# A change to a kernel

A Trainium2 kernel in Tile for eight cores. Each change is traced through the code before it is run; then its result is given, and at the end why.

## The reference

~~~python
import numpy as np
import jax
import jax.numpy as jnp
def _softmax(x, axis=-1):
    return jax.nn.softmax(x, axis=axis)
def _gelu(x):
    return jax.nn.gelu(x, approximate=True)
def _silu(x):
    return jax.nn.silu(x)
def _sigmoid(x):
    return jax.nn.sigmoid(x)
def _layernorm(x, axis=-1, eps=1e-05):
    m = jnp.mean(x, axis=axis, keepdims=True)
    v = jnp.var(x, axis=axis, keepdims=True)
    return (x - m) / jnp.sqrt(v + eps)
def _scatter_add(tgt, idx, src, axis=0):
    return tgt.at[idx].add(src)
def _segment_sum(src, seg, n):
    return jax.ops.segment_sum(src, seg, n)
kernel_name = 'mk_seq_postln_d1_jaxref_r4_96a1fb'
def setup_float32(seed: int=0):
    np.random.seed(seed)
    _w = jnp.asarray
    def _L0_attn_setup():
        import jax, jax.numpy as jnp
        import numpy as np
        B, T, D, H = (4, 512, 256, 16)
        HD = D // H
        NEG = -np.finfo(np.float32).max
        key = jax.random.key(0)
        ks = jax.random.split(key, 9)
        s = 1.0 / np.sqrt(D)
        return {'x': jax.random.normal(ks[0], (B, T, D), jnp.float32), 'wq': jax.random.normal(ks[1], (D, D), jnp.float32) * s, 'bq': jax.random.normal(ks[2], (D,), jnp.float32) * 0.02, 'wk': jax.random.normal(ks[3], (D, D), jnp.float32) * s, 'bk': jax.random.normal(ks[4], (D,), jnp.float32) * 0.02, 'wv': jax.random.normal(ks[5], (D, D), jnp.float32) * s, 'bv': jax.random.normal(ks[6], (D,), jnp.float32) * 0.02, 'wo': jax.random.normal(ks[7], (D, D), jnp.float32) * s, 'bo': jax.random.normal(ks[8], (D,), jnp.float32) * 0.02}
    _L0_attn_in = _L0_attn_setup()
    def _L0_ffn_setup():
        import jax, jax.numpy as jnp
        import numpy as np
        D_MODEL = 256
        D_FF = 1024
        NUM_EXPERTS = 8
        B, N = (16, 256)
        key = jax.random.key(0)
        ks = jax.random.split(key, 7)
        s_in = 1.0 / np.sqrt(D_MODEL)
        s_ff = 1.0 / np.sqrt(D_FF)
        return {'x': jax.random.normal(ks[0], (B, N, D_MODEL), dtype=jnp.float32), 'Wr': jax.random.uniform(ks[1], (D_MODEL, NUM_EXPERTS), jnp.float32, -s_in, s_in), 'br': jax.random.uniform(ks[2], (NUM_EXPERTS,), jnp.float32, -s_in, s_in), 'W1': jax.random.uniform(ks[3], (NUM_EXPERTS, D_MODEL, D_FF), jnp.float32, -s_in, s_in), 'b1': jax.random.uniform(ks[4], (NUM_EXPERTS, D_FF), jnp.float32, -s_in, s_in), 'W2': jax.random.uniform(ks[5], (NUM_EXPERTS, D_FF, D_MODEL), jnp.float32, -s_ff, s_ff), 'b2': jax.random.uniform(ks[6], (NUM_EXPERTS, D_MODEL), jnp.float32, -s_ff, s_ff)}
    _L0_ffn_in = _L0_ffn_setup()
    _d = {'L0_attn_x': _L0_attn_in['x'], 'L0_attn_wq': _L0_attn_in['wq'], 'L0_attn_bq': _L0_attn_in['bq'], 'L0_attn_wk': _L0_attn_in['wk'], 'L0_attn_bk': _L0_attn_in['bk'], 'L0_attn_wv': _L0_attn_in['wv'], 'L0_attn_bv': _L0_attn_in['bv'], 'L0_attn_wo': _L0_attn_in['wo'], 'L0_attn_bo': _L0_attn_in['bo'], 'L0_ffn_Wr': _L0_ffn_in['Wr'], 'L0_ffn_br': _L0_ffn_in['br'], 'L0_ffn_W1': _L0_ffn_in['W1'], 'L0_ffn_b1': _L0_ffn_in['b1'], 'L0_ffn_W2': _L0_ffn_in['W2'], 'L0_ffn_b2': _L0_ffn_in['b2']}
    _x0 = _d['L0_attn_x']
    _d['L0_attn_x'] = jax.random.normal(jax.random.fold_in(jax.random.key(0), 1), (4, 1024, 256), dtype=_x0.dtype)
    del _x0
    return _d
def reference_float32(L0_attn_x, L0_attn_wq, L0_attn_bq, L0_attn_wk, L0_attn_bk, L0_attn_wv, L0_attn_bv, L0_attn_wo, L0_attn_bo, L0_ffn_Wr, L0_ffn_br, L0_ffn_W1, L0_ffn_b1, L0_ffn_W2, L0_ffn_b2):
    def _L0_attn_ref(x, wq, bq, wk, bk, wv, bv, wo, bo):
        import jax, jax.numpy as jnp
        import numpy as np
        B, T, D, H = (4, 512, 256, 16)
        HD = D // H
        NEG = -np.finfo(np.float32).max
        b, t, d = x.shape
        def proj(w, bias):
            y = x @ w + bias
            return y.reshape(b, t, H, HD).transpose(0, 2, 1, 3)
        q = proj(wq, bq)
        k = proj(wk, bk)
        v = proj(wv, bv)
        scale = 1.0 / np.sqrt(HD).astype(np.float32)
        scores = jnp.einsum('bhqd,bhkd->bhqk', q, k) * scale
        mask = jnp.triu(jnp.full((t, t), NEG, jnp.float32), k=1)
        attn = jax.nn.softmax(scores + mask, axis=-1)
        out = jnp.einsum('bhqk,bhkd->bhqd', attn, v)
        out = out.transpose(0, 2, 1, 3).reshape(b, t, d)
        return out @ wo + bo
    def _L0_ffn_ref(x, Wr, br, W1, b1, W2, b2):
        import jax, jax.numpy as jnp
        import numpy as np
        D_MODEL = 256
        D_FF = 1024
        NUM_EXPERTS = 8
        B, N = (16, 256)
        scores = jnp.einsum('bh,he->be', x.mean(axis=1), Wr) + br
        top1 = jnp.argmax(scores, axis=-1)
        w1 = W1[top1]
        c1 = b1[top1]
        w2 = W2[top1]
        c2 = b2[top1]
        h = jax.nn.relu(jnp.einsum('bnh,bhf->bnf', x, w1) + c1[:, None, :])
        out = jnp.einsum('bnf,bfh->bnh', h, w2) + c2[:, None, :]
        return out
    x = L0_attn_x
    x = _layernorm(x + _L0_attn_ref(x, L0_attn_wq, L0_attn_bq, L0_attn_wk, L0_attn_bk, L0_attn_wv, L0_attn_bv, L0_attn_wo, L0_attn_bo), axis=-1)
    x = _layernorm(x + _L0_ffn_ref(x, L0_ffn_Wr, L0_ffn_br, L0_ffn_W1, L0_ffn_b1, L0_ffn_W2, L0_ffn_b2), axis=-1)
    return x
_drawn_inputs = setup_float32
def setup_float32(seed=0):
    import zlib
    import numpy as np
    out = dict(_drawn_inputs(seed))
    spreads = {}
    factors = {'L0_attn_bq': 8.0,
     'L0_attn_bk': 64.0,
     'L0_attn_bo': 2.962,
     'L0_ffn_b1': 4.001,
     'L0_ffn_b2': 3.171,
     'L0_attn_bv': 2.737}
    for name, (base, spread) in spreads.items():
        noise = np.random.default_rng([zlib.crc32(name.encode()), seed]).standard_normal(out[name].shape)
        drawn = base * np.exp(spread * noise) if base else spread * noise
        out[name] = jnp.asarray(drawn.astype(out[name].dtype))
    for name, factor in factors.items():
        out[name] = (out[name] * factor).astype(out[name].dtype)
    return out
def setup_inputs():
    return {k: jnp.asarray(v).astype(jnp.bfloat16) for k, v in setup_float32(0).items()}
def reference(**inputs):
    out = reference_float32(**{k: v.astype(jnp.float32) for k, v in inputs.items()})
    return jax.tree.map(lambda v: v.astype(jnp.bfloat16), out)
~~~

## The kernel

This version passes the check below.

~~~python
import concourse.bass as bass
from concourse import mybir
from concourse.libnrt import get_dma_mask_from_physical, logical_to_physical_core_id, PhysicalAddress
from concourse.masks import make_identity
BF = mybir.dt.bfloat16
F32 = mybir.dt.float32
I32 = mybir.dt.int32
U32 = mybir.dt.uint32
ACT = mybir.ActivationFunctionType
ALU = mybir.AluOpType
ET = mybir.EngineType
EPS = 1e-5
GROUP = [list(range(8))]
def input_shard_spec():
    return {"L0_attn_x": (("core_a", "core_b"), None, None)}
def _route(arm, target):
    rp = logical_to_physical_core_id(target, arm.node_id_4)
    pa = PhysicalAddress.from_phys(rp, arm.node_id_4)
    return pa, get_dma_mask_from_physical(arm.pa.phys, rp)
def kernel(tc, ins, outs):
    nc = tc.nc
    out = outs[0]
    V, S, G, PE = nc.vector, nc.scalar, nc.gpsimd, nc.tensor
    x = ins["L0_attn_x"]
    with tc.sbuf_pool(name="sb", bufs=1) as sb, tc.sbuf_pool(name="wk", bufs=2) as wk, \
            tc.psum_pool(name="ps", bufs=1) as ps:
        xn = sb.tile([128, 8, 256], BF, name="xn")
        wq = sb.tile([128, 2, 256], BF, name="wq")
        wkk = sb.tile([128, 2, 256], BF, name="wkk")
        wv = sb.tile([128, 2, 256], BF, name="wv")
        wo = sb.tile([128, 2, 256], BF, name="wo")
        brow = sb.tile([6, 128], BF, name="brow")
        b1row = sb.tile([64, 128], BF, name="b1row")
        bo = sb.tile([1, 256], BF, name="bo")
        b2 = sb.tile([1, 8, 256], BF, name="b2")
        br = sb.tile([1, 8], BF, name="br")
        wr = sb.tile([128, 2, 8], BF, name="wr")
        xo = sb.tile([128, 4, 256], BF, name="xo")
        w1 = sb.tile([128, 8, 2, 1024], BF, name="w1")
        w2 = sb.tile([128, 8, 8, 256], BF, name="w2")
        xv = x[0].rearrange("(n p) d -> p n d", p=128)
        def wview(nm):
            return ins[nm].rearrange("(k p) f -> p k f", p=128)
        nc.sync.dma_start(out=xn[:, 0:2], in_=xv[:, 0:2])
        S.dma_start(out=wkk[:], in_=wview("L0_attn_wk"))
        S.dma_start(out=wq[:], in_=wview("L0_attn_wq"))
        for i, nm in enumerate(("L0_attn_bq", "L0_attn_bk", "L0_attn_bv")):
            G.dma_start(out=brow[2 * i:2 * i + 2, :], in_=ins[nm].rearrange("(m p) -> m p", p=128))
        nc.sync.dma_start(out=xn[:, 2:4], in_=xv[:, 2:4])
        nc.sync.dma_start(out=wv[:], in_=wview("L0_attn_wv"))
        for t in range(2, 4):
            nc.sync.dma_start(out=xn[:, 2 * t:2 * t + 2], in_=xv[:, 2 * t:2 * t + 2])
        par_sp = nc.sync.partition_id() % 2
        nc.sync.dma_start(out=wo[:], in_=wview("L0_attn_wo"))
        nc.sync.dma_start(
            out=xo[:].rearrange("p n (o d) -> p n o d", o=1),
            in_=x[0].rearrange("(n p two) d -> p n two d", p=128, two=2)[:, :, bass.ds(par_sp, 1), :])
        nc.sync.dma_start(out=bo[:], in_=ins["L0_attn_bo"].rearrange("(o f) -> o f", o=1))
        nc.sync.dma_start(out=wr[:], in_=ins["L0_ffn_Wr"].rearrange("(k p) f -> p k f", p=128))
        nc.sync.dma_start(out=br[:], in_=ins["L0_ffn_br"].rearrange("(o f) -> o f", o=1))
        nc.sync.dma_start(out=b2[:], in_=ins["L0_ffn_b2"].rearrange("(o e) f -> o e f", o=1))
        nc.sync.dma_start(out=b1row[:], in_=ins["L0_ffn_b1"].rearrange("e (f p) -> (e f) p", p=128))
        for e in range(8):
            nc.sync.dma_start(out=w1[:, e], in_=ins["L0_ffn_W1"][e].rearrange("(k p) f -> p k f", p=128))
            nc.sync.dma_start(out=w2[:, e], in_=ins["L0_ffn_W2"][e].rearrange("(k p) f -> p k f", p=128))
        ident = sb.tile([128, 128], BF, name="ident")
        V.memset(ident[:], 0.0)
        make_identity(nc, ident[:], nomemset=True)
        wz = sb.tile([128, 512], BF, name="wz")
        V.memset(wz[:], 0.0)
        warm = sb.tile([1, 1], F32, name="warm")
        V.memset(warm[:], 0.0)
        S.activation(warm[:], warm[:], ACT.Exp)
        qmask = sb.tile([128, 2], F32, name="qmask")
        V.memset(qmask[:], 1.0)
        for a in range(4):
            G.affine_select(out=qmask[32 * a:32 * a + 32, 0:1], in_=qmask[32 * a:32 * a + 32, 0:1], pattern=[[0, 1]],
                            compare_op=ALU.is_ge, fill=0.0, base=15, channel_multiplier=-1)
            G.affine_select(out=qmask[32 * a:32 * a + 32, 1:2], in_=qmask[32 * a:32 * a + 32, 1:2], pattern=[[0, 1]],
                            compare_op=ALU.is_ge, fill=0.0, base=-16, channel_multiplier=1)
        m2 = sb.tile([128, 2, 64], BF, name="m2")
        V.memset(m2[:], 1.0)
        for c in range(2):
            G.affine_select(out=m2[0:64, c], in_=m2[0:64, c], pattern=[[1, 64]], compare_op=ALU.is_ge, fill=0.0,
                            base=0, channel_multiplier=-1)
            G.affine_select(out=m2[64:128, c], in_=m2[64:128, c], pattern=[[1, 64]], compare_op=ALU.is_ge, fill=0.0,
                            base=-(1 - c), channel_multiplier=-1)
        par_g = G.partition_id() % 2
        mask = sb.tile([128, 2, 64], BF, name="mask")
        for r in range(2):
            G.tensor_copy(mask[:, r:r + 1, :], m2[:, bass.ds(par_g, 1), :])
        ones = sb.tile([128, 1], BF, name="ones")
        V.memset(ones[:], 1.0)
        onesr = sb.tile([1, 128], BF, name="onesr")
        V.memset(onesr[:], 1.0)
        epst = sb.tile([128, 1], F32, name="epst")
        V.memset(epst[:], EPS)
        NP = 4
        pbuf = []
        for i in range(NP):
            pb = sb.tile([128, 2, 2, 1024], BF, name=f"pb{i}")
            V.memset(pb[:, :, :, 0:64], 0.0)
            pbuf.append(pb)
        va = []
        for t in range(4):
            v_ = sb.tile([128, 2, 16, 17], BF, name=f"va{t}")
            V.memset(v_[:, :, :, 16:17], 1.0)
            va.append(v_)
        rc = sb.tile([1, 8], F32, name="rc")
        V.memset(rc[:], 0.0)
        ev_t = [sb.tile([128, 8, 256], BF, name=f"every{t}") for t in range(4)]
        wrf = sb.tile([128, 2, 8], F32, name="wrf")
        brh = sb.tile([1, 8], F32, name="brh")
        par_pe = PE.partition_id() % 2
        def mi(dt=F32):
            if dt == F32:
                return ps.tile([128, 512], F32, name="mi", tag="mi", bufs=1)
            return ps.tile([128, 1024], BF, name="mi", tag="mi", bufs=1)
        def sct():
            return ps.tile([128, 2, 512], F32, name="sc", tag="sc", bufs=3)
        def obank():
            return ps.tile([128, 512], F32, name="o", tag="o", bufs=1)
        bcol = sb.tile([128, 6], F32, name="bcol")
        xT = [sb.tile([128, 2, 2, 2, 64], BF, name=f"xT{t}") for t in range(4)]
        kT = [sb.tile([128, 2, 256], BF, name=f"kT{t}") for t in range(4)]
        qT = [sb.tile([128, 2, 2, 128], BF, name=f"qT{t}") for t in range(4)]
        def ch_x(t, p, split=False):
            for kt in range(2):
                for b in range(2):
                    c = (kt * 2 + b) * 128
                    PE.transpose(p[:, c:c + 128], xn[:, 2 * t + b, kt * 128:kt * 128 + 128], ident[:])
            for kt in range(2):
                src = p[:, kt * 256:kt * 256 + 256].rearrange("p (b i two) -> p b two i", b=2, two=2)
                if split and kt:
                    S.copy(xT[t][:, kt], src)
                else:
                    V.tensor_copy(xT[t][:, kt], src)
        def ch_q(t, p):
            for m in range(2):
                for kt in range(2):
                    PE.matmul(p[:, m * 128:m * 128 + 128], lhsT=wq[:, kt, m * 128:m * 128 + 128],
                              rhs=xT[t][:, kt, :, bass.ds(par_pe, 1), :].rearrange("p b o i -> p b (o i)"),
                              start=kt == 0, stop=kt == 1)
            for m in range(2):
                V.scalar_tensor_tensor(
                    qT[t][:, m], p[:, m * 128:m * 128 + 128].unsqueeze(1).to_broadcast([128, 2, 128]), bcol[:, m:m + 1],
                    qmask[:].unsqueeze(2).to_broadcast([128, 2, 128]), op0=ALU.add, op1=ALU.mult)
        def ch_k(t, p, act=False):
            for m in range(2):
                for kt in range(2):
                    PE.matmul(p[:, m * 256:m * 256 + 256], lhsT=wkk[:, kt, m * 128:m * 128 + 128],
                              rhs=xT[t][:, kt].rearrange("p b two i -> p (b two i)"), start=kt == 0, stop=kt == 1)
            if act:
                for m in range(2):
                    S.activation(kT[t][:, m], p[:, m * 256:m * 256 + 256], ACT.Identity, bias=bcol[:, 2 + m:3 + m])
            else:
                V.tensor_tensor(kT[t][:], p[:, 0:512].rearrange("p (m k) -> p m k", m=2),
                                bcol[:, 2:4].unsqueeze(2).to_broadcast([128, 2, 256]), op=ALU.add)
        def ch_v(t, p):
            for b in range(2):
                for kt in range(2):
                    PE.matmul(p[:, b * 256:b * 256 + 256], lhsT=xT[t][:, kt, b].rearrange("p two i -> p (two i)"),
                              rhs=wv[:, kt], start=kt == 0, stop=kt == 1)
            V.tensor_copy(va[t][:, :, :, 0:16], p[:, 0:512].rearrange("p (b h d) -> p b h d", b=2, h=16))
        def s_piece(dst, t, u, g, s, k):
            m, rg = u // 2, 2 * (u % 2) + g
            rows = slice(32 * rg, 32 * rg + 32)
            q = qT[t][rows, m, s, 64:128] if k == 2 * t + 1 else qT[t][rows, m, s, 0:128]
            PE.matmul(dst, lhsT=kT[k // 2][rows, m, (k % 2) * 128:(k % 2) * 128 + 128], rhs=q, start=True, stop=True,
                      tile_position=(32 * rg, 0))
        def units(t):
            d = [2 * t + 1, 2 * t]
            rest = list(range(2 * t))
            if t == 0:
                return [[(0, d), (1, d)]]
            if t == 1:
                return [[(s, d + rest)] for s in range(2)]
            if t == 2:
                return [[(0, d), (1, d)], [(0, rest)], [(1, rest)]]
            return [[(0, d + rest[:2])], [(0, rest[2:])], [(1, d + rest[:2])], [(1, rest[2:])]]
        def poff(t, k):
            return 64 if k == 2 * t + 1 else 128 if k == 2 * t else 256 + 128 * k
        def unit(t, u, pb, un):
            sp = sct()
            col = 0
            segs = []
            for s, blks in un:
                c0 = col
                for k in blks:
                    w = 64 if k == 2 * t + 1 else 128
                    for g in range(2):
                        s_piece(sp[:, g, col:col + w], t, u, g, s, k)
                    col += w
                segs.append((s, col - c0, poff(t, blks[0])))
            s, w, o = segs[0]
            n = len(segs)
            if n == 2:
                S.activation(pb[:, :, :, o:o + w], sp[:, :, 0:2 * w].rearrange("p g (s w) -> p g s w", s=2),
                             ACT.Exp, scale=0.25)
            else:
                S.activation(pb[:, :, s, o:o + w], sp[:, :, 0:w], ACT.Exp, scale=0.25)
            if un[0][1][0] == 2 * t + 1:
                tgt = pb[:, :, s:s + n, 64:192]
                V.tensor_tensor(tgt, tgt, mask[:].rearrange("p a b -> p (a b)").unsqueeze(1).unsqueeze(1)
                                .to_broadcast([128, 2, n, 128]), op=ALU.mult)
        def pv(t, u, s, pb, o):
            for g in range(2):
                h = 8 * (u // 2) + 2 * (2 * (u % 2) + g) + s
                blks = [2 * t + 1, 2 * t] + list(range(2 * t))
                for i, k in enumerate(blks):
                    off = 0 if k == 2 * t + 1 else poff(t, k)
                    PE.matmul(o[:, h, :], lhsT=pb[:, g, s, off:off + 128], rhs=va[k // 2][:, k % 2, h, :],
                              start=i == 0, stop=i == len(blks) - 1)
        bop = sb.tile([1, 256], BF, name="bop")
        bvb = sb.tile([128, 2], BF, name="bvb")
        x1 = [sb.tile([128, 256], BF, name=f"x1_{t}") for t in range(4)]
        x1T = sb.tile([128, 2, 512], BF, name="x1T")
        csum = sb.tile([128, 2, 4], F32, name="csum")
        b1T = sb.tile([128, 64], F32, name="b1T")
        def rstd_dve(var):
            nv = wk.tile([128, 1], F32, name="nv")
            V.tensor_scalar(nv[:], var, scalar1=EPS, scalar2=-0.5, op0=ALU.add, op1=ALU.mult)
            ve = wk.tile([128, 1], F32, name="ve")
            V.tensor_scalar(ve[:], var, scalar1=EPS, scalar2=None, op0=ALU.add)
            y = wk.tile([128, 1], F32, name="y")
            V.tensor_scalar(y[:].bitcast(I32), ve[:].bitcast(I32), scalar1=-0.5, scalar2=float(0x5f3759df),
                            op0=ALU.mult, op1=ALU.add)
            a = wk.tile([128, 1], F32, name="a")
            for _ in range(3):
                V.scalar_tensor_tensor(a[:], y[:], nv[:], y[:], op0=ALU.mult, op1=ALU.mult)
                V.scalar_tensor_tensor(y[:], a[:], 1.5, y[:], op0=ALU.add, op1=ALU.mult)
            return y
        def rstd_act(var):
            sd = wk.tile([128, 1], F32, name="sd")
            S.activation(sd[:], var, ACT.Sqrt, bias=epst[:])
            y = wk.tile([128, 1], F32, name="yy")
            V.reciprocal(y[:], sd[:])
            return y
        def stats(y_ps):
            st = wk.tile([128, 6], F32, name="st")
            V.bn_stats(out=st[:], in_=y_ps)
            mv = wk.tile([128, 2], F32, name="mv")
            V.bn_aggr(out=mv[:], in_=st[:])
            return mv
        def scale_shift(dst, src, mv, r):
            V.tensor_scalar(dst, src, scalar1=mv[:, 0:1], scalar2=r[:], op0=ALU.subtract, op1=ALU.mult)
        def p_bo():
            p = mi()
            for kt in range(2):
                PE.matmul(p[0:1, 0:256], lhsT=bvb[:, kt:kt + 1], rhs=wo[:, kt], start=kt == 0, stop=False)
            PE.matmul(p[0:1, 0:256], lhsT=ones[0:1, :], rhs=bo[:], start=False, stop=True)
            V.tensor_copy(bop[:], p[0:1, 0:256])
        def p_b1():
            p = mi(BF)
            PE.transpose(p[:, 0:64], b1row[:], ident[0:64, 0:64])
            V.tensor_copy(b1T[:], p[:, 0:64])
        at_ = {}
        def p_norm(t, o):
            rec = wk.tile([128, 16], F32, name="rec")
            V.reciprocal(rec[:], o[:, :, 16])
            at = wk.tile([128, 16, 16], BF, name="at")
            V.tensor_tensor(at[:], o[:, :, 0:16], rec[:].unsqueeze(2).to_broadcast([128, 16, 16]), op=ALU.mult)
            at_[t] = at
        def p_at(t):
            p = mi(BF)
            at = at_[t]
            for kt in range(2):
                PE.transpose(p[:, kt * 128:kt * 128 + 128], at[:, 8 * kt:8 * kt + 8, :].rearrange("p h d -> p (h d)"),
                             ident[:])
            aT = wk.tile([128, 2, 128], BF, name="aT")
            V.tensor_copy(aT[:].rearrange("p a b -> p (a b)"), p[:, 0:256])
            at_[t] = aT
        def p_y(t, last):
            y = mi()
            PE.matmul(y[:, 0:256], lhsT=ident[:], rhs=xo[:, t], start=True, stop=False)
            PE.matmul(y[:, 0:256], lhsT=onesr[:], rhs=bop[:], start=False, stop=False)
            for kt in range(2):
                PE.matmul(y[:, 0:256], lhsT=at_[t][:, kt], rhs=wo[:, kt], start=False, stop=kt == 1)
            if last:
                mv = stats(y[:, 0:256])
                scale_shift(x1[t][:], y[:, 0:256], mv, rstd_act(mv[:, 1:2]))
            else:
                ys = wk.tile([128, 256], F32, name="ys")
                V.tensor_copy(ys[:], y[:, 0:256])
                mv = stats(ys[:])
                scale_shift(x1[t][:], ys[:], mv, rstd_dve(mv[:, 1:2]))
        def p_c(t):
            p = mi()
            for kt in range(2):
                PE.matmul(p[:, kt:kt + 1], lhsT=x1[t][:, kt * 128:kt * 128 + 128], rhs=ones[:], start=True, stop=True)
            V.tensor_copy(csum[:, :, t], p[:, 0:2])
        def p_xt(t, last):
            p = mi(BF)
            for kt in range(2):
                PE.transpose(p[:, kt * 128:kt * 128 + 128], x1[t][:, kt * 128:kt * 128 + 128], ident[:])
            dst = x1T[:, :, t * 128:t * 128 + 128]
            src = p[:, 0:256].rearrange("p (a b) -> p a b", a=2)
            (S.copy if last else V.tensor_copy)(dst, src)
        def main(cc):
            cc.wait_entry_barrier(synchronizes=[rc[:]] + [e[:] for e in ev_t])
            with tc.manual_schedule(engines={ET.PE, ET.Activation}):
                attention()
            G.tensor_copy(wrf[:], wr[:])
            G.tensor_scalar(brh[:], br[:], scalar1=0.5, scalar2=None, op0=ALU.mult)
            router(cc)
        def attention():
            wo_ = obank()
            for _ in range(5):
                PE.matmul(wo_[:], lhsT=ident[:], rhs=wz[:], start=True, stop=True)
            A = sct()
            ch_x(0, A[:, 0].bitcast(BF), split=True)
            bp = A[:, 1].bitcast(BF)
            PE.transpose(bp[:, 0:6], brow[:], ident[0:6, 0:6])
            V.tensor_copy(bcol[:], bp[:, 0:6])
            B = sct()
            ch_q(0, B[:, 0])
            ch_k(0, B[:, 1], act=True)
            ch_x(1, mi(BF))
            C = sct()
            ch_v(0, C[:, 0])
            ob = obank()
            ch_k(1, ob)
            G.tensor_copy(bvb[:], bcol[:, 4:6])
            fill = [(0, lambda: ch_q(1, mi())), (1, lambda: ch_v(1, mi())), (2, p_bo)]
            for t, st in ((2, 4), (3, 12)):
                for j, f in enumerate((lambda p, t=t: ch_x(t, p), lambda p, t=t: ch_q(t, p), lambda p, t=t: ch_k(t, p),
                                       lambda p, t=t: ch_v(t, p))):
                    fill.append((st + j, (lambda f=f, j=j: f(mi(BF if j == 0 else F32)))))
            fill.append((26, p_b1))
            pvs = []
            n = q = 0
            for t in range(4):
                o = [None]
                for u in range(4):
                    pb = pbuf[q % NP]
                    q += 1
                    us = units(t)
                    for i, un in enumerate(us):
                        unit(t, u, pb, un)
                        ready = n + 3
                        if i == len(us) - 1 or (t == 3 and i == 1) or (t == 2 and i == 1):
                            both = t == 0
                            for s in ((0, 1) if both else (0,) if i != len(us) - 1 else (1,)):
                                pvs.append((ready, t, u, s, pb, o))
                        if t == 1 and i == 0:
                            pvs.append((ready, t, u, 0, pb, o))
                        fill.sort(key=lambda z: z[0])
                        if fill and fill[0][0] <= n:
                            fill.pop(0)[1]()
                        while pvs and pvs[0][0] <= n:
                            run_pv(pvs.pop(0), fill, n)
                        n += 1
            while fill:
                fill.pop(0)[1]()
            while pvs:
                run_pv(pvs.pop(0), None, n)
        def run_pv(item, fill, n):
            _, t, u, s, pb, o = item
            if o[0] is None:
                o[0] = obank()
            ov = o[0][:, 0:272].rearrange("p (h d) -> p h d", h=16)
            pv(t, u, s, pb, ov)
            if u == 3 and s == 1:
                if t == 3:
                    sq = sb.tile([1, 1], F32, name="sq")
                    S.activation(sq[:], pb[0:1, 0, 1, 1023:1024], ACT.Sqrt)
                p_norm(t, ov)
                if t < 3:
                    fill += [(n + 2, lambda: p_at(t)), (n + 3, lambda: p_y(t, False)), (n + 7, lambda: p_c(t)),
                             (n + 8, lambda: p_xt(t, False))]
                else:
                    p_at(3)
                    p_y(3, True)
                    p_c(3)
                    p_xt(3, True)
        def router(cc):
            rs = sb.tile([128, 2], F32, name="rs")
            V.tensor_reduce(rs[:], csum[:], axis=mybir.AxisListType.X, op=ALU.add)
            pr = obank()
            for kt in range(2):
                PE.matmul(pr[0:1, 0:8], lhsT=rs[:, kt:kt + 1], rhs=wrf[:, kt], start=kt == 0, stop=kt == 1)
            sc = sb.tile([1, 8], F32, name="scr")
            V.scalar_tensor_tensor(sc[:], pr[0:1, 0:8], 1.0 / 1024.0, brh[:], op0=ALU.mult, op1=ALU.add)
            wp = mi()
            for _ in range(10):
                PE.matmul(wp[:], lhsT=ident[:], rhs=x1T[:, 0], start=True, stop=True)
            for arm in tc.SwitchCoreId([ET.Pool], n=128):
                pa, _ = _route(arm, arm.logical ^ 1)
                cc.remote_dma(rc[:], sc[:], remote_sem=cc.sems[4], pid=pa.pnc, routing_id=pa.rid, dma_engine_mask=0x1)
            cc.wait_inc(cc.sems[4], 1, acquire=[rc[:]])
            tot = sb.tile([1, 8], F32, name="tot")
            V.tensor_add(tot[:], sc[:], rc[:])
            mx = sb.tile([1, 8], F32, name="mx")
            ix = sb.tile([1, 8], U32, name="ix")
            V.max(mx[:], tot[:])
            V.max_index(ix[:], mx[:], tot[:])
            ev = nc.values_load(ix[0:1, 0:1], engines=[ET.PE, ET.Activation, ET.DVE], min_val=0, max_val=7,
                                skip_runtime_bounds_check_because="max_index over eight scores is in 0..7")
            with tc.manual_schedule(engines={ET.PE, ET.Activation, ET.DVE}):
                ffn(cc, ev)
        def ffn(cc, ev):
            b1v = b1T[:].rearrange("p (e f) -> p e f", e=8)
            hT = [sb.tile([128, 512], BF, name=f"hT{f}") for f in range(8)]
            for f in range(8):
                if f % 2 == 0:
                    ph = sct()
                for kt in range(2):
                    PE.matmul(ph[:, f % 2], lhsT=w1[:, bass.ds(ev, 1), kt, f * 128:f * 128 + 128].rearrange("p o f -> p (o f)"),
                              rhs=x1T[:, kt], start=kt == 0, stop=kt == 1)
                if f % 2 == 0:
                    S.activation(hT[f][:], ph[:, f % 2], ACT.Relu, bias=b1v[:, bass.ds(ev, 1), f])
                else:
                    V.tensor_scalar(hT[f][:], ph[:, f % 2], scalar1=b1v[:, bass.ds(ev, 1), f], scalar2=0.0,
                                    op0=ALU.add, op1=ALU.max)
            ys = [mi()[:, 0:256], obank()[:, 0:256]] + [sct()[:, 0, 0:256] for _ in range(2)]
            for t in range(4):
                yy = ys[t]
                PE.matmul(yy, lhsT=ident[:], rhs=x1[t][:], start=True, stop=False)
                PE.matmul(yy, lhsT=onesr[:], rhs=b2[:, bass.ds(ev, 1), :].rearrange("p o f -> p (o f)"), start=False, stop=False)
                for f in range(8):
                    PE.matmul(yy, lhsT=hT[f][:, t * 128:t * 128 + 128],
                              rhs=w2[:, bass.ds(ev, 1), f, :].rearrange("p o f -> p (o f)"), start=False, stop=f == 7)
                mv = stats(yy)
                scale_shift(ev_t[t][:, 0], yy, mv, rstd_act(mv[:, 1:2]))
            for arm in tc.SwitchCoreId([ET.Pool, ET.SP], n=128):
                me = arm.logical % 8
                root = arm.logical - me
                for t in range(4):
                    if me:
                        pa, mk = _route(arm, root)
                        cc.remote_dma(ev_t[t][:, me], ev_t[t][:, 0], remote_sem=cc.sems[t], pid=pa.pnc,
                                      routing_id=pa.rid, dma_engine_mask=mk)
                    else:
                        if t == 0:
                            cc.wait_entry_barrier(synchronizes=[e[:] for e in ev_t])
                        tot_inc = 0
                        for r in range(1, 8):
                            rp = logical_to_physical_core_id(root + r, arm.node_id_4)
                            tot_inc += bin(get_dma_mask_from_physical(rp, arm.pa.phys)).count("1")
                        cc.wait_inc(cc.sems[t], tot_inc, acquire=[ev_t[t][:]])
                        nc.sync.dma_start(
                            out=out[:, 256 * t:256 * t + 256, :].rearrange("b (i two) d -> i b (two d)", two=2),
                            in_=ev_t[t][:].rearrange("p (b c) d -> p b (c d)", b=4))
        with tc.collective(replica_groups=GROUP, shared_outs=[rc[:]] + [e[:] for e in ev_t], sems=5) as cc:
            main(cc)
~~~

## The check

Each version is built for the chip and then run in the instruction-level simulator with its race detector on. The run must end, and the outputs must be finite and agree with the reference within bounds. A version can fail by a data race, a semaphore race, a deadlock, NaN or inf, wrong values, a read of memory that it has not written, or a refusal by the build. The simulator fills memory that was never written with NaN and refuses most reads of bytes that still belong to an earlier tile. Tile gives a tile its slot at its first write; tiles of one tag take their slots in the order in which the code first writes them, while other ready work may be reordered; a deadlock over slots is found when the kernel is built. The race detector takes semaphore waits and drains, with what follows from them, as order. Queue order serves between TensorE's matmuls and transposes, except in the row-tile case below; on another engine it does not order a compute instruction's write after an earlier compute instruction's read, whatever the distance. It also counts as data races, when nothing orders them, two engines on one PSUM bank and 32-partition quadrant, reads included; two matmuls from different row tiles of one tiling mode into one bank and quadrant; and two Pool instructions in which different Q7 cores both read or both write the same 16 partitions, the cores being counted from each operand's start partition. A wait on an engine's compute instruction covers its earlier compute instructions. Most reads of SBUF or PSUM bytes last written under another tensor's name are refused, padding included.

## Change 1, to the kernel above

~~~diff
--- before.py
+++ after.py
@@ -32,22 +32,23 @@
         brow = sb.tile([6, 128], BF, name="brow")
         b1row = sb.tile([64, 128], BF, name="b1row")
         bo = sb.tile([1, 256], BF, name="bo")
-        b2 = sb.tile([1, 8, 256], BF, name="b2")
+        b2 = sb.tile([128, 8, 256], BF, name="b2")
         br = sb.tile([1, 8], BF, name="br")
         wr = sb.tile([128, 2, 8], BF, name="wr")
         xo = sb.tile([128, 4, 256], BF, name="xo")
         w1 = sb.tile([128, 8, 2, 1024], BF, name="w1")
         w2 = sb.tile([128, 8, 8, 256], BF, name="w2")
+        G.memset(b2[:], 0.0)
         xv = x[0].rearrange("(n p) d -> p n d", p=128)
         def wview(nm):
             return ins[nm].rearrange("(k p) f -> p k f", p=128)
         nc.sync.dma_start(out=xn[:, 0:2], in_=xv[:, 0:2])
-        S.dma_start(out=wkk[:], in_=wview("L0_attn_wk"))
         S.dma_start(out=wq[:], in_=wview("L0_attn_wq"))
+        nc.sync.dma_start(out=wkk[:], in_=wview("L0_attn_wk"))
         for i, nm in enumerate(("L0_attn_bq", "L0_attn_bk", "L0_attn_bv")):
             G.dma_start(out=brow[2 * i:2 * i + 2, :], in_=ins[nm].rearrange("(m p) -> m p", p=128))
         nc.sync.dma_start(out=xn[:, 2:4], in_=xv[:, 2:4])
-        nc.sync.dma_start(out=wv[:], in_=wview("L0_attn_wv"))
+        S.dma_start(out=wv[:], in_=wview("L0_attn_wv"))
         for t in range(2, 4):
             nc.sync.dma_start(out=xn[:, 2 * t:2 * t + 2], in_=xv[:, 2 * t:2 * t + 2])
         par_sp = nc.sync.partition_id() % 2
@@ -58,16 +59,16 @@
         nc.sync.dma_start(out=bo[:], in_=ins["L0_attn_bo"].rearrange("(o f) -> o f", o=1))
         nc.sync.dma_start(out=wr[:], in_=ins["L0_ffn_Wr"].rearrange("(k p) f -> p k f", p=128))
         nc.sync.dma_start(out=br[:], in_=ins["L0_ffn_br"].rearrange("(o f) -> o f", o=1))
-        nc.sync.dma_start(out=b2[:], in_=ins["L0_ffn_b2"].rearrange("(o e) f -> o e f", o=1))
+        nc.sync.dma_start(out=b2[0:1], in_=ins["L0_ffn_b2"].rearrange("(o e) f -> o e f", o=1))
         nc.sync.dma_start(out=b1row[:], in_=ins["L0_ffn_b1"].rearrange("e (f p) -> (e f) p", p=128))
         for e in range(8):
             nc.sync.dma_start(out=w1[:, e], in_=ins["L0_ffn_W1"][e].rearrange("(k p) f -> p k f", p=128))
             nc.sync.dma_start(out=w2[:, e], in_=ins["L0_ffn_W2"][e].rearrange("(k p) f -> p k f", p=128))
+        wz = sb.tile([128, 512], BF, name="wz")
+        V.memset(wz[:], 0.0)
         ident = sb.tile([128, 128], BF, name="ident")
         V.memset(ident[:], 0.0)
         make_identity(nc, ident[:], nomemset=True)
-        wz = sb.tile([128, 512], BF, name="wz")
-        V.memset(wz[:], 0.0)
         warm = sb.tile([1, 1], F32, name="warm")
         V.memset(warm[:], 0.0)
         S.activation(warm[:], warm[:], ACT.Exp)
@@ -91,8 +92,9 @@
             G.tensor_copy(mask[:, r:r + 1, :], m2[:, bass.ds(par_g, 1), :])
         ones = sb.tile([128, 1], BF, name="ones")
         V.memset(ones[:], 1.0)
-        onesr = sb.tile([1, 128], BF, name="onesr")
-        V.memset(onesr[:], 1.0)
+        onesr = sb.tile([128, 128], BF, name="onesr")
+        G.memset(onesr[:], 0.0)
+        G.memset(onesr[0:1, :], 1.0)
         epst = sb.tile([128, 1], F32, name="epst")
         V.memset(epst[:], EPS)
         NP = 4
@@ -111,47 +113,51 @@
         ev_t = [sb.tile([128, 8, 256], BF, name=f"every{t}") for t in range(4)]
         wrf = sb.tile([128, 2, 8], F32, name="wrf")
         brh = sb.tile([1, 8], F32, name="brh")
+        def bank(k, dt=F32):
+            n = 512 if dt == F32 else 1024
+            return ps.tile([128, n], dt, name=f"bank{k}", tag=f"bank{k}{n}", bufs=1, offset=2048 * k)
+        def mi(dt=F32):
+            return bank(6, dt)
+        def obank():
+            return bank(7)
+        scn = [0]
+        def sct():
+            k = scn[0] % 3
+            scn[0] += 1
+            return ps.tile([128, 2, 512], F32, name=f"sc{k}", tag=f"sc{k}", bufs=1, offset=4096 * k)
+        wb = obank()
+        for _ in range(5):
+            PE.matmul(wb[:], lhsT=wz[:, 0:128], rhs=wz[:], start=True, stop=True)
         par_pe = PE.partition_id() % 2
-        def mi(dt=F32):
-            if dt == F32:
-                return ps.tile([128, 512], F32, name="mi", tag="mi", bufs=1)
-            return ps.tile([128, 1024], BF, name="mi", tag="mi", bufs=1)
-        def sct():
-            return ps.tile([128, 2, 512], F32, name="sc", tag="sc", bufs=3)
-        def obank():
-            return ps.tile([128, 512], F32, name="o", tag="o", bufs=1)
         bcol = sb.tile([128, 6], F32, name="bcol")
         xT = [sb.tile([128, 2, 2, 2, 64], BF, name=f"xT{t}") for t in range(4)]
         kT = [sb.tile([128, 2, 256], BF, name=f"kT{t}") for t in range(4)]
         qT = [sb.tile([128, 2, 2, 128], BF, name=f"qT{t}") for t in range(4)]
-        def ch_x(t, p, split=False):
+        def ch_x(t, p, act=False):
             for kt in range(2):
                 for b in range(2):
                     c = (kt * 2 + b) * 128
                     PE.transpose(p[:, c:c + 128], xn[:, 2 * t + b, kt * 128:kt * 128 + 128], ident[:])
             for kt in range(2):
                 src = p[:, kt * 256:kt * 256 + 256].rearrange("p (b i two) -> p b two i", b=2, two=2)
-                if split and kt:
-                    S.copy(xT[t][:, kt], src)
-                else:
-                    V.tensor_copy(xT[t][:, kt], src)
-        def ch_q(t, p):
-            for m in range(2):
+                (S.copy if act else V.tensor_copy)(xT[t][:, kt], src)
+        def ch_q(t, p, ms=(0, 1)):
+            for m in ms:
                 for kt in range(2):
                     PE.matmul(p[:, m * 128:m * 128 + 128], lhsT=wq[:, kt, m * 128:m * 128 + 128],
                               rhs=xT[t][:, kt, :, bass.ds(par_pe, 1), :].rearrange("p b o i -> p b (o i)"),
                               start=kt == 0, stop=kt == 1)
-            for m in range(2):
+            for m in ms:
                 V.scalar_tensor_tensor(
                     qT[t][:, m], p[:, m * 128:m * 128 + 128].unsqueeze(1).to_broadcast([128, 2, 128]), bcol[:, m:m + 1],
                     qmask[:].unsqueeze(2).to_broadcast([128, 2, 128]), op0=ALU.add, op1=ALU.mult)
-        def ch_k(t, p, act=False):
-            for m in range(2):
+        def ch_k(t, p, act=False, ms=(0, 1)):
+            for m in ms:
                 for kt in range(2):
                     PE.matmul(p[:, m * 256:m * 256 + 256], lhsT=wkk[:, kt, m * 128:m * 128 + 128],
                               rhs=xT[t][:, kt].rearrange("p b two i -> p (b two i)"), start=kt == 0, stop=kt == 1)
             if act:
-                for m in range(2):
+                for m in ms:
                     S.activation(kT[t][:, m], p[:, m * 256:m * 256 + 256], ACT.Identity, bias=bcol[:, 2 + m:3 + m])
             else:
                 V.tensor_tensor(kT[t][:], p[:, 0:512].rearrange("p (m k) -> p m k", m=2),
@@ -211,11 +217,13 @@
                     off = 0 if k == 2 * t + 1 else poff(t, k)
                     PE.matmul(o[:, h, :], lhsT=pb[:, g, s, off:off + 128], rhs=va[k // 2][:, k % 2, h, :],
                               start=i == 0, stop=i == len(blks) - 1)
-        bop = sb.tile([1, 256], BF, name="bop")
+        bop = sb.tile([128, 256], BF, name="bop")
+        G.memset(bop[:], 0.0)
         bvb = sb.tile([128, 2], BF, name="bvb")
         x1 = [sb.tile([128, 256], BF, name=f"x1_{t}") for t in range(4)]
         x1T = sb.tile([128, 2, 512], BF, name="x1T")
-        csum = sb.tile([128, 2, 4], F32, name="csum")
+        c012 = sb.tile([128, 2], F32, name="c012")
+        c3 = sb.tile([128, 2], F32, name="c3")
         b1T = sb.tile([128, 64], F32, name="b1T")
         def rstd_dve(var):
             nv = wk.tile([128, 1], F32, name="nv")
@@ -249,7 +257,7 @@
             for kt in range(2):
                 PE.matmul(p[0:1, 0:256], lhsT=bvb[:, kt:kt + 1], rhs=wo[:, kt], start=kt == 0, stop=False)
             PE.matmul(p[0:1, 0:256], lhsT=ones[0:1, :], rhs=bo[:], start=False, stop=True)
-            V.tensor_copy(bop[:], p[0:1, 0:256])
+            V.tensor_copy(bop[0:1, :], p[0:1, 0:256])
         def p_b1():
             p = mi(BF)
             PE.transpose(p[:, 0:64], b1row[:], ident[0:64, 0:64])
@@ -284,18 +292,27 @@
                 V.tensor_copy(ys[:], y[:, 0:256])
                 mv = stats(ys[:])
                 scale_shift(x1[t][:], ys[:], mv, rstd_dve(mv[:, 1:2]))
-        def p_c(t):
+        def p_cx(t, last):
             p = mi()
-            for kt in range(2):
-                PE.matmul(p[:, kt:kt + 1], lhsT=x1[t][:, kt * 128:kt * 128 + 128], rhs=ones[:], start=True, stop=True)
-            V.tensor_copy(csum[:, :, t], p[:, 0:2])
-        def p_xt(t, last):
-            p = mi(BF)
-            for kt in range(2):
-                PE.transpose(p[:, kt * 128:kt * 128 + 128], x1[t][:, kt * 128:kt * 128 + 128], ident[:])
+            pb = p[:].bitcast(BF)
+            for kt in range(2):
+                PE.matmul(p[:, 256 + kt:257 + kt], lhsT=x1[t][:, kt * 128:kt * 128 + 128], rhs=ones[:], start=True, stop=True)
+            if last:
+                V.tensor_copy(c3[:], p[:, 256:258])
+                p = bank(0, BF)
+                pb = p[:]
+            for kt in range(2):
+                PE.transpose(pb[:, kt * 128:kt * 128 + 128], x1[t][:, kt * 128:kt * 128 + 128], ident[:])
             dst = x1T[:, :, t * 128:t * 128 + 128]
-            src = p[:, 0:256].rearrange("p (a b) -> p a b", a=2)
-            (S.copy if last else V.tensor_copy)(dst, src)
+            src = pb[:, 0:256].rearrange("p (a b) -> p a b", a=2)
+            if last:
+                S.copy(dst, src)
+                return
+            V.tensor_copy(dst, src)
+            if t == 0:
+                V.tensor_copy(c012[:], p[:, 256:258])
+            else:
+                V.tensor_tensor(c012[:], c012[:], p[:, 256:258], op=ALU.add)
         def main(cc):
             cc.wait_entry_barrier(synchronizes=[rc[:]] + [e[:] for e in ev_t])
             with tc.manual_schedule(engines={ET.PE, ET.Activation}):
@@ -304,29 +321,46 @@
             G.tensor_scalar(brh[:], br[:], scalar1=0.5, scalar2=None, op0=ALU.mult)
             router(cc)
         def attention():
-            wo_ = obank()
-            for _ in range(5):
-                PE.matmul(wo_[:], lhsT=ident[:], rhs=wz[:], start=True, stop=True)
-            A = sct()
-            ch_x(0, A[:, 0].bitcast(BF), split=True)
-            bp = A[:, 1].bitcast(BF)
-            PE.transpose(bp[:, 0:6], brow[:], ident[0:6, 0:6])
-            V.tensor_copy(bcol[:], bp[:, 0:6])
-            B = sct()
-            ch_q(0, B[:, 0])
-            ch_k(0, B[:, 1], act=True)
-            ch_x(1, mi(BF))
-            C = sct()
-            ch_v(0, C[:, 0])
-            ob = obank()
-            ch_k(1, ob)
+            b0, b1, b2_, b3, b4, b5 = bank(0, BF), bank(1, BF), bank(2, BF), bank(3, BF), bank(4), bank(5)
+            for kt, p in ((0, b0), (1, b1)):
+                for b in range(2):
+                    PE.transpose(p[:, b * 128:b * 128 + 128], xn[:, b, kt * 128:kt * 128 + 128], ident[:])
+                src = p[:, 0:256].rearrange("p (b i two) -> p b two i", b=2, two=2)
+                (S.copy if kt else V.tensor_copy)(xT[0][:, kt], src)
+            PE.transpose(b2_[:, 0:6], brow[:], ident[0:6, 0:6])
+            V.tensor_copy(bcol[:], b2_[:, 0:6])
+            ch_x(1, b3, act=True)
+            ch_q(0, b4, (0,))
+            ch_k(0, b5, True, (0,))
+            g6, g7 = mi(), obank()
+            ch_q(0, g6, (1,))
+            ch_k(0, g7, True, (1,))
             G.tensor_copy(bvb[:], bcol[:, 4:6])
-            fill = [(0, lambda: ch_q(1, mi())), (1, lambda: ch_v(1, mi())), (2, p_bo)]
-            for t, st in ((2, 4), (3, 12)):
-                for j, f in enumerate((lambda p, t=t: ch_x(t, p), lambda p, t=t: ch_q(t, p), lambda p, t=t: ch_k(t, p),
-                                       lambda p, t=t: ch_v(t, p))):
-                    fill.append((st + j, (lambda f=f, j=j: f(mi(BF if j == 0 else F32)))))
-            fill.append((26, p_b1))
+            def extra(n):
+                if n == 0:
+                    ch_q(1, bank(4))
+                    ch_k(1, bank(5))
+                if n == 1:
+                    ch_v(0, mi())
+                    ch_v(1, obank())
+            fill = {}
+            def at(n, f):
+                while n in fill:
+                    n += 1
+                fill[n] = f
+            def chunk_at(t, steps):
+                fs = (lambda: ch_x(t, mi(BF)), lambda: ch_q(t, mi()), lambda: ch_k(t, mi()), lambda: ch_v(t, mi()))
+                for st, f in zip(steps, fs):
+                    at(st, f)
+            chunk_at(2, (3, 5, 7, 9))
+            chunk_at(3, (11, 13, 15, 17))
+            at(6, p_bo)
+            at(36, p_b1)
+            post_at = {0: (12, 14, 19), 1: (16, 18, 23), 2: (28, 30, 34)}
+            for t, (a_, y_, c_) in post_at.items():
+                at(a_, lambda t=t: p_at(t))
+                at(y_, lambda t=t: p_y(t, False))
+                at(c_, lambda t=t: p_cx(t, False))
             pvs = []
             n = q = 0
             for t in range(4):
@@ -337,24 +371,19 @@
                     us = units(t)
                     for i, un in enumerate(us):
                         unit(t, u, pb, un)
-                        ready = n + 3
-                        if i == len(us) - 1 or (t == 3 and i == 1) or (t == 2 and i == 1):
-                            both = t == 0
-                            for s in ((0, 1) if both else (0,) if i != len(us) - 1 else (1,)):
-                                pvs.append((ready, t, u, s, pb, o))
-                        if t == 1 and i == 0:
-                            pvs.append((ready, t, u, 0, pb, o))
-                        fill.sort(key=lambda z: z[0])
-                        if fill and fill[0][0] <= n:
-                            fill.pop(0)[1]()
+                        extra(n)
+                        done = {0: ((0, 1),), 1: ((0,), (1,)), 2: ((), (0,), (1,)), 3: ((), (0,), (), (1,))}[t][i]
+                        for s in done:
+                            pvs.append((n + 3, t, u, s, pb, o))
+                        if n in fill:
+                            fill.pop(n)()
                         while pvs and pvs[0][0] <= n:
-                            run_pv(pvs.pop(0), fill, n)
+                            run_pv(pvs.pop(0))
                         n += 1
-            while fill:
-                fill.pop(0)[1]()
+            assert not fill, fill
             while pvs:
-                run_pv(pvs.pop(0), None, n)
-        def run_pv(item, fill, n):
+                run_pv(pvs.pop(0))
+        def run_pv(item):
             _, t, u, s, pb, o = item
             if o[0] is None:
                 o[0] = obank()
@@ -365,23 +394,18 @@
                     sq = sb.tile([1, 1], F32, name="sq")
                     S.activation(sq[:], pb[0:1, 0, 1, 1023:1024], ACT.Sqrt)
                 p_norm(t, ov)
-                if t < 3:
-                    fill += [(n + 2, lambda: p_at(t)), (n + 3, lambda: p_y(t, False)), (n + 7, lambda: p_c(t)),
-                             (n + 8, lambda: p_xt(t, False))]
-                else:
+                if t == 3:
                     p_at(3)
                     p_y(3, True)
-                    p_c(3)
-                    p_xt(3, True)
+                    p_cx(3, True)
         def router(cc):
-            rs = sb.tile([128, 2], F32, name="rs")
-            V.tensor_reduce(rs[:], csum[:], axis=mybir.AxisListType.X, op=ALU.add)
-            pr = obank()
-            for kt in range(2):
-                PE.matmul(pr[0:1, 0:8], lhsT=rs[:, kt:kt + 1], rhs=wrf[:, kt], start=kt == 0, stop=kt == 1)
+            pr = bank(1)
+            for i, c in enumerate((c012, c3)):
+                for kt in range(2):
+                    PE.matmul(pr[0:1, 0:8], lhsT=c[:, kt:kt + 1], rhs=wrf[:, kt], start=i + kt == 0, stop=i + kt == 2)
             sc = sb.tile([1, 8], F32, name="scr")
             V.scalar_tensor_tensor(sc[:], pr[0:1, 0:8], 1.0 / 1024.0, brh[:], op0=ALU.mult, op1=ALU.add)
-            wp = mi()
+            wp = bank(2)
             for _ in range(10):
                 PE.matmul(wp[:], lhsT=ident[:], rhs=x1T[:, 0], start=True, stop=True)
             for arm in tc.SwitchCoreId([ET.Pool], n=128):
@@ -402,21 +426,22 @@
             b1v = b1T[:].rearrange("p (e f) -> p e f", e=8)
             hT = [sb.tile([128, 512], BF, name=f"hT{f}") for f in range(8)]
             for f in range(8):
-                if f % 2 == 0:
-                    ph = sct()
+                ph = bank(f % 4)
                 for kt in range(2):
-                    PE.matmul(ph[:, f % 2], lhsT=w1[:, bass.ds(ev, 1), kt, f * 128:f * 128 + 128].rearrange("p o f -> p (o f)"),
+                    PE.matmul(ph[:], lhsT=w1[:, bass.ds(ev, 1), kt, f * 128:f * 128 + 128].rearrange("p o f -> p (o f)"),
                               rhs=x1T[:, kt], start=kt == 0, stop=kt == 1)
                 if f % 2 == 0:
-                    S.activation(hT[f][:], ph[:, f % 2], ACT.Relu, bias=b1v[:, bass.ds(ev, 1), f])
+                    S.activation(hT[f][:], ph[:], ACT.Relu, bias=b1v[:, bass.ds(ev, 1), f])
                 else:
-                    V.tensor_scalar(hT[f][:], ph[:, f % 2], scalar1=b1v[:, bass.ds(ev, 1), f], scalar2=0.0,
+                    V.tensor_scalar(hT[f][:], ph[:], scalar1=b1v[:, bass.ds(ev, 1), f], scalar2=0.0,
                                     op0=ALU.add, op1=ALU.max)
-            ys = [mi()[:, 0:256], obank()[:, 0:256]] + [sct()[:, 0, 0:256] for _ in range(2)]
+            ys = [bank(4 + t) for t in range(4)]
             for t in range(4):
-                yy = ys[t]
+                yy = ys[t][:, 0:256]
                 PE.matmul(yy, lhsT=ident[:], rhs=x1[t][:], start=True, stop=False)
                 PE.matmul(yy, lhsT=onesr[:], rhs=b2[:, bass.ds(ev, 1), :].rearrange("p o f -> p (o f)"), start=False, stop=False)
+            for t in range(4):
+                yy = ys[t][:, 0:256]
                 for f in range(8):
                     PE.matmul(yy, lhsT=hT[f][:, t * 128:t * 128 + 128],
                               rhs=w2[:, bass.ds(ev, 1), f, :].rearrange("p o f -> p (o f)"), start=False, stop=f == 7)
~~~

### Trace

1. Hunks in order.
 - `b2` becomes 128 partitions, zeroed by `G.memset`; its DMA now targets `b2[0:1]`.
 - The `wkk` DMA moves to sync and `wv` to the scalar queue.
 - `wz` is set before `ident`.
 - `onesr` becomes [128,128] with row 0 ones.
 - PSUM: `bank(k)` at `offset=2048*k` with one tag per dtype, `sct` at `4096*k` with tags sc0..sc2; `mi` is bank 6, `obank` bank 7. Five warm matmuls move ahead of `main`.
 - `ch_x`, `ch_q`, `ch_k` gain `act`/`ms`.
 - `bop` becomes 128 partitions, zeroed by Pool; `csum` is replaced by `c012` and `c3`.
 - `p_c` and `p_xt` merge into `p_cx`.
 - `attention` gets a new opening, `extra`, and `fill` as a dict of fixed steps.
 - `router` uses banks 1 and 2; `ffn` uses banks 0..3 and 4..7.

2. Bias operands. `lhsT=onesr[:]` has K=128 and M=128, and `rhs=b2[:, ds(ev,1), :]` is [128,256]. Are rows 1..127 finite? `G.memset(b2[:], 0.0)` covers all 128 partitions, then the DMA rewrites partition 0. `onesr` is zero except row 0, so the product is 1*b2[0,ev]. `bop` likewise: `G.memset(bop[:], 0.0)`, then `V.tensor_copy(bop[0:1, :], ...)`. No NaN arises from 0*garbage. Across engines, Tile orders these writes by their overlap.

3. Do the two Pool memsets on `onesr` clash over cores? Both start at partition 0. Partitions 0..15 belong to core 0 in the first, and partition 0 belongs to core 0 in the second. The same core writes in both, and the write-after-write is a tracked dependency.

4. DMA moves: each destination is written once and read later, and only the issuing queue changes. `b2` holds 4096 bytes per partition before and after, `onesr` 256 and `bop` 512, so SBUF scarcely grows.

5. Warm matmuls. `wb` is bank 7 and reads only `wz`, which `V.memset(wz[:], 0.0)` fills. Nothing reads `wb`. The next bank 7 tile is `g7`, also written by full-array TensorE matmuls, so queue order serves.

6. Opening. `b0`/`b1` each receive two transposes at BF columns 0..255; V copies `xT[0][:,0]` and S copies `xT[0][:,1]`. `b2_` columns 0..5 feed `bcol`. `b3` receives `ch_x(1)`, whose two S copies read columns 0..511, all written. `b4` carries q for m=0 in columns 0..127, `b5` k for m=0 in 0..255, `g6` q for m=1 in 128..255, `g7` k for m=1 in 256..511. Each evacuation reads exactly the columns written. With `act=True`, `ms` governs both loops; the V branch of `ch_k` runs only with the full `ms`. No bank is shared by two live tiles.

7. Overlap across tags. Step n=0 writes sc0, the bytes of `b0` and `b1`; n=1 writes sc1, over `b2_` and `b3`; then n=2 writes sc2, over banks 4 and 5, which `extra(0)` filled again through `bank(4)` and `bank(5)`. Could unit 2 overwrite bank 5 before V has read `ch_k(1)`? That rests on the allocator treating tiles at overlapping explicit offsets as sharing memory. The printed lines state the placement, and a tile's slot is taken at its first write after the earlier owner's release; how `offset=` does this across tags lies in the builder, whose lines are not printed.

8. Given that rule, can a slot cycle form? PE is scheduled by hand. At n=0: sc0, then banks 4 and 5; at n=1: sc1, then banks 6 and 7; at n=2: sc2 waits for V reads of banks 4 and 5, which depend only on earlier PE work. At n=3: sc0 waits for exp 0. ACT's order is the opening copies, then exps in unit order. Every wait points backwards in PE order.

9. Exp n writes `pb` after the pv that last read it. q=4 (n=4) needs pv of q=0, issued at n=3. q=5 at n=6 needs the pv issued at n=4. q=8 at n=12 needs t=1, u=0, issued at n=7 and 8. q=12 at n=24 needs those at 16 and 17. All precede.

10. Fill steps. Units per t are 4, 8, 12 and 16, so n runs 0..39. Keys are 3,5,7,9; 11,13,15,17; 6; 36; 12,14,19; 16,18,23; 28,30,34. No key collides and all lie below 40, so `assert not fill` holds. Chunk 2 finishes q and k at 7 and v at 9, before n=12; chunk 3 finishes at 17, before n=24. The last pv of t=0 is ready at 3+3=6, of t=1 at 14, of t=2 at 26; `p_at` comes at 12, 16 and 28. `p_bo` at 6 precedes `p_y(0)` at 14. `va[0]` and `va[1]` come at n=1, before the first pv at n=3.

11. `done` table: t=1 gives s=0 then 1; t=2 gives s=0 at i=1 and s=1 at i=2; t=3 gives s=0 at i=1 and s=1 at i=3. This matches `units`. Each `obank()` for a new t comes after `p_norm` of the previous t: n=7 after 6, 16 after 14, 28 after 26.

12. `p_cx`: matmuls write fp32 columns 256 and 257 (bytes 1024..1031), transposes write bytes 0..511 through `bitcast(BF)`. Do the transposes destroy the sums? The Trainium skill's PSUM page says a 2-byte transpose clears the bank's written bits and overwrites only its own words; data elsewhere in the bank stays. Both matmuls are complete one-shot groups, so cleared bits cost nothing. The transposes have unit step and even runs, so elements land at their own addresses. V's reads follow the PE writes within one tensor, which Tile's bank tracker serializes.

13. `c012` is first written at t=0 (n=19), then added at 23 and 34. The last call copies `c3` and moves to `bank(0, BF)`; n=39 uses sc0 (39%3=0), already consumed by its exp. `S.copy` covers 256 columns, all written.

14. Router: `i + kt` runs 0,1,1,2, so start fires once and stop once. Sum c012+c3 equals the old reduction up to rounding. `wp` in bank 2 follows sc1 of n=37.

15. Row tiles: `s_piece` uses rg=2*(u%2)+g, with g choosing the bank. Two units sharing a bank are separated by an exp that reads it. Different row tiles of two units therefore never meet unsynchronised; for the units, the PSUM page's warning on row tiles is met.

16. FFN: `ph` f=4 reuses bank 0 after ACT reads f=0; f=5 reuses bank 1 after V reads f=1. `ys` uses banks 4..7, whose last owners are sc2 (n=38), the c3 tile and the o tile, all consumed earlier. Four open accumulation groups sit in four different banks, so no `first_mm` clears another's bits, per the same PSUM page. Each yy gets one start, and its stop at f=7.

17. Weighing. No traced place fails. The riskiest new access is the reuse of one bank under several tags, such as sc2 over `bank(5)`; it closes on `offset=2048 * k` and `offset=4096 * k` naming the same bytes to one pool, with a slot taken at its tile's first write after the earlier owner's release. A race or build refusal there is the residual risk. The forecast is a pass.

Verdict before the run: it passes the check (chance of passing: 77 in 100).

### Result

The version passed the check.

## Why change 1 passed

A near version gave wrong values:

~~~text
AssertionError: relative error 5.716389e-02 > 2e-2
assert 0.05716388501467657 < 0.02
~~~

From that version to this one:

~~~diff
--- before.py
+++ after.py
@@ -39,4 +39,5 @@
         w1 = sb.tile([128, 8, 2, 1024], BF, name="w1")
         w2 = sb.tile([128, 8, 8, 256], BF, name="w2")
+        G.memset(b2[:], 0.0)
         xv = x[0].rearrange("(n p) d -> p n d", p=128)
         def wview(nm):
@@ -95,5 +96,4 @@
         G.memset(onesr[:], 0.0)
         G.memset(onesr[0:1, :], 1.0)
-        G.memset(b2[:], 0.0)
         epst = sb.tile([128, 1], F32, name="epst")
         V.memset(epst[:], EPS)
~~~

The easiest place to break is the widened `b2`. The changed kernel multiplies `onesr[:]`, zero below row 0, by all 128 partitions of `b2`, so rows 1 to 127 need finite bytes, while partition 0 must hold the bias when the matmul reads it. `G.memset(b2[:], 0.0)` and `nc.sync.dma_start(out=b2[0:1], ...)` both write partition 0. Tile derives the order of overlapping writes from the order of the code, so the later line wins. In the passing version the memset stands before `xv`, ahead of the DMA.

The near version has the same memset after `G.memset(onesr[0:1, :], 1.0)`, below the DMA. There the two writes are ordered as well, so no race is reported: the memset wipes the loaded row, the product adds 0 and the expert's output bias is lost. The result is finite and wrong, which agrees with "relative error 5.716389e-02 > 2e-2". The message names no line; the moved memset is the only difference, so the tie is firm. The deciding rule is Tile's program-order dependency, read together with the code. The kernel before the change had `b2` as one partition, written by the DMA alone, so nothing there could be overwritten.

The trace in hindsight. The forecast was right. Step 2 decided it: it asked about rows 1..127 and set down that the memset covers all partitions and "then the DMA rewrites partition 0", which is the order that the near version reverses. The last step, however, ranked bank reuse as the riskiest access and not this order. The recounts agree: 40 units, 19 `fill` keys without collision, start and stop sums 0, 1, 1, 2, and 39%3=0. Step 7 rested on how the builder treats overlapping `offset=` tiles of different tags, which is not printed; the pass settles that doubt for the build and the simulator only. A chip run is not run.

To carry over. When a tile is widened and zero-filled so that a matmul may read its padding, check that the fill stands before the load in the code: Tile keeps overlapping writes in that order, and a fill placed later silently erases the data.
